# Start-up projection of the first pair on the tensor engine, and the order of the last pair's layer-norm tail on the vector engine

A Trainium2 kernel in raw Bass, reviewed for correctness before it was run.

## The reference

~~~python
import numpy as np
import jax
import jax.numpy as jnp
def _softmax(x, axis=-1):
    return jax.nn.softmax(x, axis=axis)
def _gelu(x):
    return jax.nn.gelu(x, approximate=True)
def _silu(x):
    return jax.nn.silu(x)
def _sigmoid(x):
    return jax.nn.sigmoid(x)
def _layernorm(x, axis=-1, eps=1e-05):
    m = jnp.mean(x, axis=axis, keepdims=True)
    v = jnp.var(x, axis=axis, keepdims=True)
    return (x - m) / jnp.sqrt(v + eps)
def _scatter_add(tgt, idx, src, axis=0):
    return tgt.at[idx].add(src)
def _segment_sum(src, seg, n):
    return jax.ops.segment_sum(src, seg, n)
kernel_name = 'mk_adj_resnorm_d1_adj_r2_788ee5'
def setup_inputs(seed: int=0):
    np.random.seed(seed)
    _w = jnp.asarray
    def _rec_inputs():
        import jax
        import jax.numpy as jnp
        _gk = jax.random.key(seed)
        x = -0.0002422 + 1 * jax.random.normal(jax.random.fold_in(_gk, 1), (32, 256, 512), jnp.float32)
        _a = jax.random.bernoulli(jax.random.fold_in(_gk, 2), 0.0625, (32, 256, 256))
        adj = _a.astype(jnp.int32)
        return (x, adj)
    x, adj = _rec_inputs()
    def _L0_gnn_setup():
        import jax, jax.numpy as jnp
        import numpy as np
        IN_DIM = 512
        OUT_DIM = 512
        BATCH = 128
        NUM_OBJS = 100
        key = jax.random.key(seed)
        k1, k2, k3, k4, k5 = jax.random.split(key, 5)
        stdv = 1.0 / np.sqrt(OUT_DIM)
        feature = jax.random.normal(k1, (BATCH, NUM_OBJS, IN_DIM), dtype=jnp.float32)
        graph = jax.random.randint(k2, (BATCH, NUM_OBJS, NUM_OBJS), 0, 2, dtype=jnp.int32)
        weight = jax.random.uniform(k3, (IN_DIM, OUT_DIM), dtype=jnp.float32, minval=-stdv, maxval=stdv)
        wq = jax.random.uniform(k4, (IN_DIM, OUT_DIM), dtype=jnp.float32, minval=-stdv, maxval=stdv)
        wk = jax.random.uniform(k5, (IN_DIM, OUT_DIM), dtype=jnp.float32, minval=-stdv, maxval=stdv)
        return {'feature': feature, 'graph': graph, 'weight': weight, 'wq': wq, 'wk': wk}
    _L0_gnn_all = _L0_gnn_setup()
    _L0_gnn_in = {k: v for k, v in _L0_gnn_all.items() if k in ('weight', 'wq', 'wk')}
    del _L0_gnn_all
    return {'x': x, 'adj': adj, 'L0_gnn_weight': _L0_gnn_in['weight'], 'L0_gnn_wq': _L0_gnn_in['wq'], 'L0_gnn_wk': _L0_gnn_in['wk']}
def reference(x, adj, L0_gnn_weight, L0_gnn_wq, L0_gnn_wk):
    import jax
    import jax.numpy as jnp
    def _L0_gnn_ref(feature, graph, weight, wq, wk):
        import jax, jax.numpy as jnp
        import numpy as np
        IN_DIM = 512
        OUT_DIM = 512
        BATCH = 128
        NUM_OBJS = 100
        output = jnp.einsum('bni,io->bno', feature, weight)
        q = jnp.einsum('bni,io->bno', feature, wq)
        k = jnp.einsum('bni,io->bno', feature, wk)
        alpha = jnp.einsum('bno,bmo->bnm', q, k)
        alpha = jnp.maximum(alpha, 0.0) * (graph != 0).astype(alpha.dtype)
        alpha = jax.nn.softmax(alpha, axis=1)
        return jnp.einsum('bnm,bmo->bno', alpha, output)
    x = _layernorm(x + _L0_gnn_ref(x, adj, L0_gnn_weight, L0_gnn_wq, L0_gnn_wk), axis=-1)
    return x
_drawn_inputs = setup_inputs
def setup_inputs(seed=0):
    import zlib
    import numpy as np
    out = dict(_drawn_inputs(seed))
    spreads = {}
    factors = {}
    for name, (base, spread) in spreads.items():
        noise = np.random.default_rng([zlib.crc32(name.encode()), seed]).standard_normal(out[name].shape)
        drawn = base * np.exp(spread * noise) if base else spread * noise
        out[name] = jnp.asarray(drawn.astype(out[name].dtype))
    for name, factor in factors.items():
        out[name] = (out[name] * factor).astype(out[name].dtype)
    return out
~~~

## The kernel before

This version passed the check below.

~~~python
from contextlib import ExitStack
import concourse.bass as bass
from concourse import mybir
ALU = mybir.AluOpType
ACT = mybir.ActivationFunctionType
F32 = mybir.dt.float32
F32R = mybir.dt.float32r
I32 = mybir.dt.int32
P = 128
EPS = 1e-5
def gnn_resnorm(nc: bass.Bass, x, x_t, adj_t, w, wq_t, wk_t, out):
    B, N, D = x.shape
    PAIRS = B // 2
    K = D // P
    M = N // P
    R = 2 * M
    assert D == 512 and 2 * N == 512 and PAIRS % 2 == 0 and PAIRS >= 4 and K == R
    x_rows = x.rearrange("(a b) (t q) d -> a q (b t) d", b=2, q=P)
    out_rows = out.rearrange("(a b) (t q) d -> a q (b t) d", b=2, q=P)
    w_rows = w.rearrange("(k q) o -> q k o", q=P)
    wq_rows = wq_t.rearrange("(k q) j -> q k j", q=P)
    wk_rows = wk_t.rearrange("(k q) i -> q k i", q=P)
    with ExitStack() as ctx:
        def sb(name, shape, dt=F32):
            return ctx.enter_context(nc.sbuf_tensor(name, shape, dt))
        def bank(name):
            return ctx.enter_context(nc.psum_tensor(name, [P, 512], F32))
        def sem(name):
            return ctx.enter_context(nc.semaphore(name))
        xt = sb("xt", [P, 2, K, 2 * N])
        xt_hi = sb("xt_hi", [P, 2, K, 2 * N], F32R)
        xt_lo = sb("xt_lo", [P, 2, K, 2 * N], F32R)
        xn = sb("xn", [P, 2, R, D])
        adj = sb("adj", [P, 2, R, N], I32)
        y = sb("y", [P, 2, R, D])
        t_hi = sb("t_hi", [P, K, 2 * N], F32R)
        t_lo = sb("t_lo", [P, K, 2 * N], F32R)
        v_hi = sb("v_hi", [P, R, D], F32R)
        v_lo = sb("v_lo", [P, R, D], F32R)
        neg_scores = sb("neg_scores", [P, R, N])
        expd = sb("expd", [P, R, N])
        p_hi = sb("p_hi", [P, R, N], F32R)
        p_lo = sb("p_lo", [P, R, N], F32R)
        neg_max = sb("neg_max", [P, R])
        exp_sum = sb("exp_sum", [P, R])
        inv_sum = sb("inv_sum", [P, R])
        y_sum = sb("y_sum", [P, R])
        neg_mean = sb("neg_mean", [P, R])
        square_sum = sb("square_sum", [P, R])
        squares = sb("squares", [P, R, D])
        var_eps = sb("var_eps", [P, R])
        rstd = sb("rstd", [P, R])
        minus_half = sb("minus_half", [P, R])
        g_hi = sb("g_hi", [P, K, D], F32R)
        g_lo = sb("g_lo", [P, K, D], F32R)
        w_hi = sb("w_hi", [P, K, D], F32R)
        w_lo = sb("w_lo", [P, K, D], F32R)
        wk_hi = sb("wk_hi", [P, K, D], F32R)
        wk_lo = sb("wk_lo", [P, K, D], F32R)
        wk_raw = sb("wk_raw", [P, K, D])
        w_raw, wq_raw = y[:, 0], y[:, 1]
        wq_hi, wq_lo = t_hi, t_lo
        t_bank = [bank(f"t_bank{i}") for i in range(2)]
        o_bank = [bank(f"o_bank{i}") for i in range(2)]
        s_bank = [bank(f"s_bank{i}") for i in range(2)]
        v_bank = [bank(f"v_bank{i}") for i in range(2)]
        v0_bank, g_bank = v_bank + t_bank, s_bank + o_bank
        x0_loaded = [sem(f"x0_loaded{k}") for k in range(K)]
        w_loaded = [sem(f"w_loaded{k}") for k in range(K)]
        wq_loaded, wk_loaded = sem("wq_loaded"), sem("wk_loaded")
        xt_loaded = [sem(f"xt_loaded{s}") for s in range(2)]
        xn_loaded = [sem(f"xn_loaded{s}") for s in range(2)]
        adj_loaded = [sem(f"adj_loaded{s}") for s in range(2)]
        y_stored = [sem(f"y_stored{s}") for s in range(2)]
        w_hi_ready, w_lo_ready = sem("w_hi_ready"), sem("w_lo_ready")
        qk_hi_ready, qk_lo_ready = sem("qk_hi_ready"), sem("qk_lo_ready")
        g_filled, g_hi_ready, g_lo_ready = sem("g_filled"), sem("g_hi_ready"), sem("g_lo_ready")
        xt_hi_ready, xt_lo_ready = sem("xt_hi_ready"), sem("xt_lo_ready")
        t_filled, t_hi_ready, t_lo_ready = sem("t_filled"), sem("t_hi_ready"), sem("t_lo_ready")
        v_filled, v_hi_ready, v_lo_ready = sem("v_filled"), sem("v_hi_ready"), sem("v_lo_ready")
        s_filled, o_filled = sem("s_filled"), sem("o_filled")
        masked, max_ready, exp_ready = sem("masked"), sem("max_ready"), sem("exp_ready")
        inv_ready, p_hi_ready, p_lo_ready = sem("inv_ready"), sem("p_hi_ready"), sem("p_lo_ready")
        added, mean_ready, squared = sem("added"), sem("mean_ready"), sem("squared")
        half_ready, var_ready, rstd_ready, normed = (
            sem("half_ready"), sem("var_ready"), sem("rstd_ready"), sem("normed"))
        x_chunks = [(0,), (1, 2), (3,), ()]
        block = ctx.enter_context(nc.Block())
        @block.sync
        def _(sp):
            def load_xt(p, slot):
                sp.dma_start(xt[:, slot], x_t[p].rearrange("q (k n) -> q k n", k=K)).then_inc(xt_loaded[slot], 16)
            def load_adj(p, slot):
                sp.dma_start(adj[:, slot], adj_t[p].rearrange("q (r n) -> q r n", r=R)).then_inc(adj_loaded[slot], 16)
            def load_xn(p, slot):
                sp.dma_start(xn[:, slot], x_rows[p]).then_inc(xn_loaded[slot], 16)
            def store(p, slot):
                sp.wait_ge(normed, R * p + R)
                sp.dma_start(out_rows[p], y[:, slot]).then_inc(y_stored[slot], 16)
            def step(p, slot, turn, more=2):
                if more >= 2:
                    sp.wait_ge(xt_lo_ready, K * p + K)
                    load_xt(p + 2, slot)
                if more >= 1:
                    sp.wait_ge(added, R * p)
                    load_xn(p + 1, 1 - slot)
                if more >= 2:
                    sp.wait_ge(masked, 2 * p + 2)
                    load_adj(p + 2, slot)
                store(p - 1, 1 - slot)
            x0 = x_t[0].rearrange("q (k n) -> q k n", k=K)
            for k in range(K):
                sp.dma_start(xt[:, 0, k], x0[:, k]).then_inc(x0_loaded[k], 16)
                sp.dma_start(w_raw[:, k], w_rows[:, k]).then_inc(w_loaded[k], 16)
            sp.dma_start(wq_raw, wq_rows).then_inc(wq_loaded, 16)
            sp.dma_start(wk_raw[:], wk_rows).then_inc(wk_loaded, 16)
            load_xt(1, 1)
            load_adj(0, 0)
            load_xn(0, 0)
            load_adj(1, 1)
            sp.wait_ge(xt_lo_ready, K)
            load_xt(2, 0)
            load_xn(1, 1)
            sp.wait_ge(masked, 2)
            load_adj(2, 0)
            with sp.Fori(0, PAIRS // 2 - 2) as i:
                step(2 * i + 1, 1, i)
                step(2 * i + 2, 0, i + 1)
            for p in range(PAIRS - 3, PAIRS):
                step(p, p % 2, p // 2, more=PAIRS - 1 - p)
            for r in range(R):
                sp.wait_ge(normed, R * (PAIRS - 1) + r + 1)
                sp.dma_start(out_rows[PAIRS - 1][:, r], y[:, 1, r]).then_inc(y_stored[1], 16)
            sp.wait_ge(y_stored[0], 16 * (PAIRS // 2))
            sp.wait_ge(y_stored[1], 16 * (PAIRS // 2 - 1 + R))
        @block.tensor
        def _(pe):
            def add_chunk(dst, a, b, first, last):
                nc.tensor.matmul(dst, a[0], b[0], start=first, stop=False)
                nc.tensor.matmul(dst, a[0], b[1], start=False, stop=False)
                return nc.tensor.matmul(dst, a[1], b[0], start=False, stop=last)
            def g_chunk(j, k):
                cols = slice(j * P, (j + 1) * P)
                return add_chunk(g_bank[j][:], (wq_hi[:, k, cols], wq_lo[:, k, cols]),
                                 (wk_hi[:, k], wk_lo[:, k]), k == 0, k == K - 1)
            def t_chunk(i, k, slot):
                cols = slice(i * P, (i + 1) * P)
                return add_chunk(t_bank[i % 2][:], (g_hi[:, k, cols], g_lo[:, k, cols]),
                                 (xt_hi[:, slot, k], xt_lo[:, slot, k]), k == 0, k == K - 1)
            def s_chunk(g, m, k, slot):
                rows, cols = slice(g * N + m * P, g * N + (m + 1) * P), slice(g * N, (g + 1) * N)
                return add_chunk(s_bank[g][:, m * N:(m + 1) * N],
                                 (xt_hi[:, slot, k, rows], xt_lo[:, slot, k, rows]),
                                 (t_hi[:, k, cols], t_lo[:, k, cols]), k == 0, k == K - 1)
            def v_chunk(r, k, slot, banks=2 * v_bank):
                rows = slice(r * P, (r + 1) * P)
                return add_chunk(banks[r][:], (xt_hi[:, slot, k, rows], xt_lo[:, slot, k, rows]),
                                 (w_hi[:, k], w_lo[:, k]), k == 0, k == K - 1)
            def o_chunk(g, n, m):
                rows, t = slice(n * P, (n + 1) * P), g * M + m
                return add_chunk(o_bank[n % 2][:], (p_hi[:, t, rows], p_lo[:, t, rows]),
                                 (v_hi[:, t], v_lo[:, t]), m == 0, m == M - 1)
            def fill_first_v():
                for k in range(K):
                    pe.wait_ge(xt_lo_ready, k + 1)
                    pe.wait_ge(w_lo_ready, k + 1)
                    for r in range(R):
                        last = v_chunk(r, k, 0, v0_bank)
                        if k == K - 1:
                            last.then_inc(v_filled, 1)
            def fill_g():
                for k in range(K):
                    pe.wait_ge(qk_lo_ready, 2 * k + 2)
                    for j in range(2):
                        last = g_chunk(j, k)
                        if k == K - 1:
                            last.then_inc(g_filled, 1)
                for j in range(2, K):
                    for k in range(K):
                        last = g_chunk(j, k)
                    last.then_inc(g_filled, 1)
            def fill_t(p, slot, first=False):
                if not first:
                    pe.wait_ge(xt_lo_ready, K * p + K)
                for i in range(K):
                    if i >= 2:
                        pe.wait_ge(t_lo_ready, K * p + i - 1)
                    for k in range(K):
                        if first and i == 0:
                            pe.wait_ge(g_lo_ready, k + 1)
                        last = t_chunk(i, k, slot)
                    last.then_inc(t_filled, 1)
            def fill_s(p, slot, first=False):
                if not first:
                    pe.wait_ge(t_lo_ready, K * p + K)
                for g in range(2):
                    for m in range(M):
                        for k in range(K):
                            if first and g == 0 and m == 0:
                                pe.wait_ge(t_lo_ready, k + 1)
                            last = s_chunk(g, m, k, slot)
                    last.then_inc(s_filled, 1)
            def fill_v(p, slot):
                for r in range(R):
                    pe.wait_ge(v_lo_ready, R * p + r - 1)
                    for k in range(K):
                        last = v_chunk(r, k, slot)
                    last.then_inc(v_filled, 1)
            def fill_o(p, first=False):
                for g in range(2):
                    if first and g == 0:
                        pe.wait_ge(p_lo_ready, R)
                    elif g == 0:
                        pe.wait_ge(p_lo_ready, R * p + M)
                    elif not first:
                        pe.wait_ge(v_lo_ready, R * p + R)
                    for n in range(M):
                        if g == 1:
                            pe.wait_ge(added, R * p + g * M + n - 1)
                        for m in range(M):
                            last = o_chunk(g, n, m)
                        last.then_inc(o_filled, 1)
            def step(p, slot, turn, first=False):
                fill_t(p, slot)
                fill_o(p - 1, first)
                fill_s(p, slot)
                fill_v(p, slot)
            fill_first_v()
            fill_g()
            fill_t(0, 0, first=True)
            fill_s(0, 0, first=True)
            step(1, 1, 0, first=True)
            step(2, 0, 1)
            with pe.Fori(1, PAIRS // 2 - 1) as i:
                step(2 * i + 1, 1, i)
                step(2 * i + 2, 0, i + 1)
            step(PAIRS - 1, 1, PAIRS // 2 - 1)
            fill_o(PAIRS - 1)
        @block.scalar
        def _(act):
            def split_x(p, slot, k):
                nc.scalar.copy(xt_hi[:, slot, k], xt[:, slot, k]).then_inc(xt_hi_ready, 1)
            def split_next_x(p, slot, turn, k):
                if k == 0:
                    act.wait_ge(xt_loaded[slot], 16 * turn + 16)
                    act.wait_ge(v_filled, R * p - R)
                split_x(p, slot, k)
            def split_v(p, r, banks=2 * v_bank):
                act.wait_ge(v_filled, R * p + r + 1)
                nc.scalar.copy(v_hi[:, r], banks[r][:]).then_inc(v_hi_ready, 1)
            def split_t(p, i):
                act.wait_ge(t_filled, K * p + i + 1)
                nc.scalar.copy(t_hi[:, i], t_bank[i % 2][:]).then_inc(t_hi_ready, 1)
            def exponent(p, r):
                act.wait_ge(max_ready, R * p + r + 1)
                nc.scalar.activation(expd[:, r], neg_scores[:, r], ACT.Exp, bias=neg_max[:, r:r + 1],
                                     scale=-1.0, accum_out=exp_sum[:, r:r + 1]).then_inc(exp_ready, 1)
            def split_p(p, r):
                if r == 0:
                    act.wait_ge(inv_ready, p + 1)
                nc.scalar.activation(p_hi[:, r], expd[:, r], ACT.Copy,
                                     scale=inv_sum[:, r:r + 1]).then_inc(p_hi_ready, 1)
            def centred_squares(p, slot, r, by_tile=False):
                if by_tile:
                    act.wait_ge(mean_ready, p + 1 + r)
                elif r == 0:
                    act.wait_ge(mean_ready, p + 1)
                nc.scalar.activation(squares[:, r], y[:, slot, r], ACT.Square, bias=neg_mean[:, r:r + 1],
                                     accum_out=square_sum[:, r:r + 1]).then_inc(squared, 1)
            def step(p, slot, turn, more=True, softmax_0=False):
                for i in range(K):
                    split_t(p, i)
                    if softmax_0 and i == 0:
                        for r in range(R):
                            split_p(0, r)
                    if more:
                        for k in x_chunks[i]:
                            split_next_x(p + 1, 1 - slot, turn, k)
                for r in range(R):
                    centred_squares(p - 1, 1 - slot, r)
                exponent(p, 0)
                exponent(p, 1)
                split_v(p, 0)
                exponent(p, 2)
                exponent(p, 3)
                split_v(p, 1)
                split_p(p, 0)
                split_p(p, 1)
                split_v(p, 2)
                split_p(p, 2)
                split_p(p, 3)
                split_v(p, 3)
            for k in range(K):
                act.wait_ge(x0_loaded[k], 16)
                split_x(0, 0, k)
                act.wait_ge(w_loaded[k], 16)
                nc.scalar.copy(w_hi[:, k], w_raw[:, k]).then_inc(w_hi_ready, 1)
            act.wait_ge(wq_loaded, 16)
            act.wait_ge(wk_loaded, 16)
            for k in range(K):
                nc.scalar.copy(wq_hi[:, k], wq_raw[:, k]).then_inc(qk_hi_ready, 1)
                nc.scalar.copy(wk_hi[:, k], wk_raw[:, k]).then_inc(qk_hi_ready, 1)
            for r in range(R):
                split_v(0, r, v0_bank)
            for j in range(K):
                act.wait_ge(g_filled, j + 1)
                nc.scalar.mul(g_hi[:, j], g_bank[j][:], -1.0).then_inc(g_hi_ready, 1)
            for i in range(K):
                split_t(0, i)
                if i == 0:
                    act.wait_ge(xt_loaded[1], 16)
                split_x(1, 1, i)
            for r in range(R):
                exponent(0, r)
            step(1, 1, 0, softmax_0=True)
            step(2, 0, 1)
            with act.Fori(1, PAIRS // 2 - 1) as i:
                step(2 * i + 1, 1, i)
                step(2 * i + 2, 0, i + 1)
            step(PAIRS - 1, 1, PAIRS // 2 - 1, more=False)
            for r in range(R):
                centred_squares(PAIRS - 1, 1, r, by_tile=True)
        @block.vector
        def _(dve):
            def rest(dst, whole, hi):
                return nc.vector.tensor_tensor(dst, whole, hi.bitcast(F32), ALU.subtract)
            def split_x(p, slot, k):
                dve.wait_ge(xt_hi_ready, K * p + k + 1)
                rest(xt_lo[:, slot, k], xt[:, slot, k], xt_hi[:, slot, k]).then_inc(xt_lo_ready, 1)
            def split_t(p, i):
                dve.wait_ge(t_hi_ready, K * p + i + 1)
                rest(t_lo[:, i], t_bank[i % 2][:], t_hi[:, i]).then_inc(t_lo_ready, 1)
            def split_v(p, r, banks=2 * v_bank):
                dve.wait_ge(v_hi_ready, R * p + r + 1)
                rest(v_lo[:, r], banks[r][:], v_hi[:, r]).then_inc(v_lo_ready, 1)
            def mask(p, slot, turn, g):
                if g == 0:
                    dve.wait_ge(adj_loaded[slot], 16 * turn + 16)
                dve.wait_ge(s_filled, 2 * p + g + 1)
                nc.vector.scalar_tensor_tensor(
                    out=neg_scores[:, g * M:(g + 1) * M], in0=adj[:, slot, g * M:(g + 1) * M], scalar=0.0,
                    in1=s_bank[g][:].rearrange("q (m n) -> q m n", m=M), op0=ALU.not_equal,
                    op1=ALU.mult).then_inc(masked, 1)
            def relu_max(p, r):
                dve.wait_ge(masked, 2 * p + r // M + 1)
                nc.vector.tensor_scalar(neg_scores[:, r], neg_scores[:, r], 0.0, None, ALU.min, ALU.min,
                                        accum_out=neg_max[:, r:r + 1]).then_inc(max_ready, 1)
            def invert(p):
                dve.wait_ge(exp_ready, R * p + R)
                nc.vector.reciprocal(inv_sum[:], exp_sum[:]).then_inc(inv_ready, 1)
            def split_p(p, r):
                if r == 0:
                    dve.wait_ge(inv_ready, p + 1)
                dve.wait_ge(p_hi_ready, R * p + r + 1)
                nc.vector.scalar_tensor_tensor(
                    out=p_lo[:, r], in0=expd[:, r], scalar=inv_sum[:, r:r + 1],
                    in1=p_hi[:, r].bitcast(F32), op0=ALU.mult, op1=ALU.subtract).then_inc(p_lo_ready, 1)
            def residual(p, slot, turn, r, first):
                if r == 0:
                    dve.wait_ge(xn_loaded[slot], 16 * turn + 16)
                    if not first:
                        dve.wait_ge(y_stored[slot], 16 * turn)
                dve.wait_ge(o_filled, R * p + r + 1)
                nc.vector.scalar_tensor_tensor(
                    out=y[:, slot, r], in0=o_bank[r % 2][:], scalar=1.0, in1=xn[:, slot, r], op0=ALU.mult,
                    op1=ALU.add, accum_out=y_sum[:, r:r + 1]).then_inc(added, 1)
            def means(p):
                dve.wait_ge(added, R * p + R)
                nc.vector.tensor_scalar_mul(neg_mean[:], y_sum[:], -1.0 / D).then_inc(mean_ready, 1)
            def variances(p):
                dve.wait_ge(squared, R * p + R)
                nc.vector.tensor_scalar(var_eps[:], square_sum[:], 1.0 / D, EPS, ALU.mult,
                                        ALU.add).then_inc(var_ready, 1)
            def normalise(p, slot, r):
                if r == 0:
                    dve.wait_ge(rstd_ready, p + 1)
                nc.vector.tensor_scalar(y[:, slot, r], y[:, slot, r], neg_mean[:, r:r + 1], rstd[:, r:r + 1],
                                        ALU.add, ALU.mult).then_inc(normed, 1)
            def finish(p, slot, turn, first=False):
                for r in range(R):
                    residual(p, slot, turn, r, first)
                means(p)
            def step(p, slot, turn, first=False, more=True, softmax_0=False):
                before = turn if slot == 1 else turn - 1
                for i in range(K):
                    split_t(p, i)
                    if softmax_0 and i == 0:
                        invert(0)
                        for r in range(R):
                            split_p(0, r)
                    if more:
                        for k in x_chunks[i]:
                            split_x(p + 1, 1 - slot, k)
                finish(p - 1, 1 - slot, before, first)
                mask(p, slot, turn, 0)
                relu_max(p, 0)
                relu_max(p, 1)
                mask(p, slot, turn, 1)
                relu_max(p, 2)
                relu_max(p, 3)
                variances(p - 1)
                split_v(p, 0)
                normalise(p - 1, 1 - slot, 0)
                normalise(p - 1, 1 - slot, 1)
                split_v(p, 1)
                invert(p)
                normalise(p - 1, 1 - slot, 2)
                normalise(p - 1, 1 - slot, 3)
                split_v(p, 2)
                for r in range(R):
                    split_p(p, r)
                split_v(p, 3)
            for k in range(K):
                split_x(0, 0, k)
                dve.wait_ge(w_hi_ready, k + 1)
                rest(w_lo[:, k], w_raw[:, k], w_hi[:, k]).then_inc(w_lo_ready, 1)
            for k in range(K):
                dve.wait_ge(qk_hi_ready, 2 * k + 2)
                rest(wq_lo[:, k], wq_raw[:, k], wq_hi[:, k]).then_inc(qk_lo_ready, 1)
                rest(wk_lo[:, k], wk_raw[:, k], wk_hi[:, k]).then_inc(qk_lo_ready, 1)
            for r in range(R):
                split_v(0, r, v0_bank)
            for j in range(K):
                dve.wait_ge(g_hi_ready, j + 1)
                nc.vector.scalar_tensor_tensor(
                    out=g_lo[:, j], in0=g_bank[j][:], scalar=-1.0, in1=g_hi[:, j].bitcast(F32),
                    op0=ALU.mult, op1=ALU.subtract).then_inc(g_lo_ready, 1)
            for i in range(K):
                split_t(0, i)
                split_x(1, 1, i)
            for g in range(2):
                mask(0, 0, 0, g)
                for r in range(g * M, (g + 1) * M):
                    relu_max(0, r)
            step(1, 1, 0, first=True, softmax_0=True)
            step(2, 0, 1, first=True)
            with dve.Fori(1, PAIRS // 2 - 1) as i:
                step(2 * i + 1, 1, i)
                step(2 * i + 2, 0, i + 1)
            step(PAIRS - 1, 1, PAIRS // 2 - 1, more=False)
            def mean_of(r):
                dve.wait_ge(added, R * (PAIRS - 1) + r + 1)
                nc.vector.tensor_scalar_mul(neg_mean[:, r:r + 1], y_sum[:, r:r + 1],
                                            -1.0 / D).then_inc(mean_ready, 1)
            def variance_of(r):
                dve.wait_ge(squared, R * (PAIRS - 1) + r + 1)
                nc.vector.tensor_scalar(var_eps[:, r:r + 1], square_sum[:, r:r + 1], 1.0 / D, EPS, ALU.mult,
                                        ALU.add).then_inc(var_ready, 1)
            def normalise_last(r):
                dve.wait_ge(rstd_ready, PAIRS + r)
                nc.vector.tensor_scalar(y[:, 1, r], y[:, 1, r], neg_mean[:, r:r + 1], rstd[:, r:r + 1],
                                        ALU.add, ALU.mult).then_inc(normed, 1)
            for r in range(R):
                residual(PAIRS - 1, 1, PAIRS // 2 - 1, r, False)
                mean_of(r)
                if r >= 1:
                    variance_of(r - 1)
                if r >= 3:
                    normalise_last(r - 3)
            variance_of(R - 1)
            for r in range(R - 3, R):
                normalise_last(r)
        @block.gpsimd
        def _(pool):
            nc.gpsimd.memset(minus_half[:], -0.5).then_inc(half_ready, 1)
            pool.wait_ge(half_ready, 1)
            with pool.Fori(0, PAIRS - 1) as p:
                pool.wait_ge(var_ready, p + 1)
                nc.gpsimd.tensor_tensor(rstd[:], var_eps[:], minus_half[:], ALU.pow).then_inc(rstd_ready, 1)
            for r in range(R):
                pool.wait_ge(var_ready, PAIRS + r)
                nc.gpsimd.tensor_tensor(rstd[:, r:r + 1], var_eps[:, r:r + 1], minus_half[:, r:r + 1],
                                        ALU.pow).then_inc(rstd_ready, 1)
def kernel(x, adj, L0_gnn_weight, L0_gnn_wq, L0_gnn_wk):
    import numpy as np
    from concourse import bacc
    from concourse.bass_utils import run_bass_kernel_spmd
    x, adj = np.asarray(x), np.asarray(adj)
    B, N, D = x.shape
    arrays = {
        "x": np.ascontiguousarray(x),
        "x_t": np.ascontiguousarray(
            x.reshape(B // 2, 2, N, D // P, P).transpose(0, 4, 3, 1, 2)).reshape(B // 2, P, -1),
        "adj_t": np.ascontiguousarray(
            adj.reshape(B // 2, 2, N, N // P, P).transpose(0, 4, 1, 3, 2)).reshape(B // 2, P, -1),
        "w": np.ascontiguousarray(L0_gnn_weight),
        "wq_t": np.ascontiguousarray(np.asarray(L0_gnn_wq).T),
        "wk_t": np.ascontiguousarray(np.asarray(L0_gnn_wk).T),
    }
    nc = bacc.Bacc("TRN2", target_bir_lowering=False, num_devices=1)
    args = [nc.dram_tensor(f"in_{name}", a.shape, mybir.dt.from_np(a.dtype), kind="ExternalInput").ap()
            for name, a in arrays.items()]
    out = nc.dram_tensor("out", x.shape, F32, kind="ExternalOutput").ap()
    gnn_resnorm(nc, *args, out)
    r = run_bass_kernel_spmd(nc, [{f"in_{name}": a for name, a in arrays.items()}], core_ids=[0])
    return r.results[0]["out"]
~~~

## The change

The first pair's V projection is split so that the tensor engine can begin the hi×hi products as soon as the scalar engine has written the high parts of x and w. The two cross products, hi×lo and lo×hi, follow once the vector engine has produced the low parts. At the other end, tiles 0 and 1 of the last pair are normalised one turn earlier, so their stores can start sooner. The `banks` argument of `v_chunk` goes away because only the steady-state path still calls it.

~~~diff
--- before.py
+++ after.py
@@ -151,24 +151,31 @@
                 rows, cols = slice(g * N + m * P, g * N + (m + 1) * P), slice(g * N, (g + 1) * N)
                 return add_chunk(s_bank[g][:, m * N:(m + 1) * N],
                                  (xt_hi[:, slot, k, rows], xt_lo[:, slot, k, rows]),
                                  (t_hi[:, k, cols], t_lo[:, k, cols]), k == 0, k == K - 1)
-            def v_chunk(r, k, slot, banks=2 * v_bank):
+            def v_chunk(r, k, slot):
                 rows = slice(r * P, (r + 1) * P)
-                return add_chunk(banks[r][:], (xt_hi[:, slot, k, rows], xt_lo[:, slot, k, rows]),
+                return add_chunk(v_bank[r % 2][:], (xt_hi[:, slot, k, rows], xt_lo[:, slot, k, rows]),
                                  (w_hi[:, k], w_lo[:, k]), k == 0, k == K - 1)
             def o_chunk(g, n, m):
                 rows, t = slice(n * P, (n + 1) * P), g * M + m
                 return add_chunk(o_bank[n % 2][:], (p_hi[:, t, rows], p_lo[:, t, rows]),
                                  (v_hi[:, t], v_lo[:, t]), m == 0, m == M - 1)
             def fill_first_v():
                 for k in range(K):
-                    pe.wait_ge(xt_lo_ready, k + 1)
-                    pe.wait_ge(w_lo_ready, k + 1)
-                    for r in range(R):
-                        last = v_chunk(r, k, 0, v0_bank)
-                        if k == K - 1:
-                            last.then_inc(v_filled, 1)
+                    for parts, x_ready, w_ready in (
+                            (((xt_hi, w_hi),), xt_hi_ready, w_hi_ready),
+                            (((xt_hi, w_lo), (xt_lo, w_hi)), xt_lo_ready, w_lo_ready)):
+                        pe.wait_ge(x_ready, k + 1)
+                        pe.wait_ge(w_ready, k + 1)
+                        for r in range(R):
+                            for left, right in parts:
+                                last = nc.tensor.matmul(
+                                    v0_bank[r][:], left[:, 0, k, r * P:(r + 1) * P], right[:, k],
+                                    start=(k == 0 and right is w_hi and left is xt_hi),
+                                    stop=(k == K - 1 and left is xt_lo))
+                            if k == K - 1 and left is xt_lo:
+                                last.then_inc(v_filled, 1)
             def fill_g():
                 for k in range(K):
                     pe.wait_ge(qk_lo_ready, 2 * k + 2)
                     for j in range(2):
@@ -454,13 +461,13 @@
                 residual(PAIRS - 1, 1, PAIRS // 2 - 1, r, False)
                 mean_of(r)
                 if r >= 1:
                     variance_of(r - 1)
-                if r >= 3:
-                    normalise_last(r - 3)
+                if r >= 2:
+                    normalise_last(r - 2)
             variance_of(R - 1)
-            for r in range(R - 3, R):
-                normalise_last(r)
+            normalise_last(R - 2)
+            normalise_last(R - 1)
         @block.gpsimd
         def _(pool):
             nc.gpsimd.memset(minus_half[:], -0.5).then_inc(half_ready, 1)
             pool.wait_ge(half_ready, 1)
~~~

## The check

The check is the build for the chip, then a run in the instruction-level simulator with its race detector on. The run must end, and the outputs must be finite and agree with the reference within bounds. The ways it can end:

A. it passes
B. a data race: two accesses to the same memory (SBUF, PSUM or DRAM) that nothing orders, a PSUM bank conflict among them
C. a semaphore race: a wait that different increments can meet, or an increment or clear that is not ordered with a wait and can change what the wait sees
D. deadlock or hang: instructions wait on each other for ever, whether the build finds the cycle, the simulator stops, or the run times out
E. NaN or inf turns up in an output or on the way
F. wrong values: finite, but they differ from the reference by more than the check allows
G. a read of memory that was never written or still holds another tile's data, or an access out of bounds
H. the build refuses the kernel: no space, an operand or instruction that the hardware rules do not allow, or a check of the builder such as low-precision accumulation
I. the chip stops the program with an error

## The review, before the run

**First V fill: operands.** The first pass of each k reads `xt_hi[:, 0, k]` and `w_hi[:, k]` after `xt_hi_ready >= k + 1` and `w_hi_ready >= k + 1`. The scalar engine alone raises both, one per k, on the copies that write those slices. The second pass adds `w_lo` and `xt_lo` after `xt_lo_ready` and `w_lo_ready` reach k + 1, which the vector engine raises on the matching subtractions. Every operand is therefore covered by a wait on its producer. The scalar engine may be writing slice k+1 meanwhile, but those bytes are disjoint.

**Accumulation flags.** `start` holds only for k = 0 with `xt_hi` and `w_hi`, so each bank gets one start, on its first matmul. The pair (`xt_lo`, `w_hi`) at k = 0 is excluded by `left is xt_hi`. `stop` holds only for `xt_lo` at k = 3, the last matmul of each bank. The identity tests compare the same tensor objects that the tuples hold. Four groups are open at once, but in four distinct banks (`v_bank + t_bank`), so no start clears another group's bits.

**Numerics.** Per bank the order is still hh, hl, lh for each k, so the sums are the same as before.

**`v_filled` count.** The increment requires `k == K - 1 and left is xt_lo`. After the inner loop `left` is `xt_hi` in the first pass and `xt_lo` in the second. That gives one increment per r, four in total, each on that bank's last matmul. The readers' `v_filled >= r + 1` therefore opens the right bank.

**Bank reuse.** `fill_g` uses `s_bank + o_bank`. `fill_t(0)` reuses `t_bank` only after `g_lo_ready`, which the vector engine raises after its reads of all four V banks. The scalar engine's reads come before those through `v_hi_ready`.

**Reuse of `xt_hi` slot 0.** The write for pair 2 follows `split_t(1, 0)`, so it waits for `t_filled >= 5`. PE reaches that only after `fill_s(0)`, so the early hi×hi reads are long past.

**`v_chunk`.** `v_bank[r % 2]` equals the old `(2 * v_bank)[r]`. The scalar and vector versions of `split_v` keep their own `banks` argument.

**Start-up progress.** The scalar and vector splits do not wait on PE, so the finer waits cannot form a cycle.

**Tail: counts.** With PAIRS = 16, fifteen `var_ready` and fifteen `rstd_ready` increments precede the tail, and `variance_of(r)` takes `var_ready` to 16 + r. The pool engine waits for `PAIRS + r` and raises `rstd_ready` to 16 + r, which is the wait in `normalise_last(r)`.

**Tail: order.** Turn 2 issues `variance_of(1)` and then `normalise_last(0)`; variance 0 went out in turn 1. Turn 3 issues `variance_of(2)` and then `normalise_last(1)`. Then come `variance_of(3)`, normalise 2 and normalise 3. Each variance precedes its normalise, and all four tiles are covered once, in order. The stores' `normed` waits of 60 + r + 1 therefore match tiles 0 to 3.

**Tail: deadlock.** `normalise_last(0)` now blocks the vector engine before `residual(3)`. It needs only `squared` and `rstd` for tile 0, which depend on `mean_of(0)`, already issued. PE's last output fill needs `added >= 62`, met by residuals 0 and 1. There is no cycle.

**Tail: races.** The in-place write of `y[:, 1, r]` follows the scalar engine's square, because `variance_of(r)` waited on `squared`. That wait also orders `neg_mean[:, r]` through `mean_ready`. The pool engine writes column r+1 of `rstd` while column r is read, and those bytes are disjoint.

The place that deserves least trust is the flag and increment logic in `fill_first_v`, where object identity decides `start`, `stop` and `v_filled`. It comes out right for every k and r.

A 95%, B 1.5%, C 0.5%, D 1%, E 0.3%, F 0.8%, G 0.3%, H 0.5%, I 0.1%

Forecast: A

## The result

The version passed the check.

## Which parts matter

Each of these was run through the same check:

- the change without its part at lines 155 to 157 (from `def v_chunk(r, k, slot, banks=2 * v_bank):`) of the kernel before: passed the check
- the change without its part at lines 458 to 462 (from `if r >= 3:`) of the kernel before: passed the check

## Why

**Early hi×hi products.** `fill_first_v` no longer waits for the low parts before its first matmul, so the hi operands need their own order. The first tuple supplies it: `(((xt_hi, w_hi),), xt_hi_ready, w_hi_ready)`. `pe.wait_ge(x_ready, k + 1)` and its twin for `w_ready` stand before the matmuls of that k. ACT alone raises both semaphores, once per k, on the copies that write the slices. The second tuple waits on `xt_lo_ready` and `w_lo_ready`, which DVE raises on its subtractions. Keeping only the low waits, and placing them before the second pass alone, would have been a slip: the hi pass of k would then have run with nothing ordering it after ACT's copies of slice k. Low waits before both passes would still have been safe, since DVE raises them after waiting for those copies, but the hi products would not have started early.

**One start per bank.** Four groups are open together, one in each bank of `v_bank + t_bank`. The Trainium skill, "PSUM — Partial Sum Buffer", states that a matmul carrying the first flag clears the written-bits of its own 2 KiB bank in the quadrants it writes, so separate banks do not disturb each other. Inside a bank, `start=(k == 0 and right is w_hi and left is xt_hi)` is true once. Without `left is xt_hi` it would also be true for (`xt_lo`, `w_hi`) at k = 0, which comes third, and the first two products of k = 0 would be overwritten. The order per bank stays hi·hi, hi·lo, lo·hi, as in `add_chunk`, so the sums keep their order.

**The count on `v_filled`.** After the loop over `parts`, `left` is `xt_hi` in the first pass and `xt_lo` in the second. `if k == K - 1 and left is xt_lo:` therefore gives four increments, each on the last matmul of its bank. Those four open `split_v` (`act.wait_ge(v_filled, R * p + r + 1)`). They also meet `act.wait_ge(v_filled, R * p - R)` for p = 2, which asks for 4 before ACT rewrites slot 0 of `xt_hi`. Without the test on `left`, the first pass at k = 3 would also have raised it, and ACT could have read banks still missing cross products.

**Bank reuse.** `t_bank` is next written by `fill_t(0, 0, first=True)`, after `pe.wait_ge(g_lo_ready, k + 1)`. DVE issues its `g_lo` work after all four `split_v(0, r, v0_bank)`, each of which waited for ACT's read.

**`v_chunk`.** `v_bank[r % 2]` names the same bank as `(2 * v_bank)[r]`. The run with the old form kept passed as well.

**The tail.** Turn 2 runs `variance_of(1)` and `normalise_last(0)`; turn 3 runs `variance_of(2)` and `normalise_last(1)`; then come `variance_of(3)` and tiles 2 and 3. With PAIRS = 16, variance r brings `var_ready` to 16 + r, gpsimd answers with `rstd_ready` 16 + r, and `normalise_last(r)` waits for that value. `dve.wait_ge(squared, R * (PAIRS - 1) + r + 1)` puts the in-place write of `y[:, 1, r]` after ACT's read. In code order `normalise_last(0)` stands before `residual` of tile 3, but all that it needs from DVE, directly or through ACT and gpsimd, was issued earlier, and PE's last fill needs `added` at 62, which tiles 0 and 1 reach. A normalise placed before its own variance in the DVE stream would wait for ever. Keeping the old closing loop `range(R - 3, R)` would normalise tile 1 twice. The run with the old tail kept passed too.

**Not settled.** Both part-removed runs kept the new `fill_first_v`; it was not taken out alone, though the kernel before ran the old one and passed. The slips above were not run. No timing is shown, so any gain is open.

## On a chip

The simulator pass leaves open whether the float32r hi and lo products round on a chip as they do in the simulator, and whether the earlier hi×hi matmuls and earlier normalise save any time; nothing shown settles either. The DVE reading its own recent `neg_mean` and `y` results is a hazard on a chip according to the Trainium skill, "VectorE: DVE Perf Modes", but the code orders those reads by waits on `added`, `squared` and `rstd_ready`.

## The review in hindsight

The forecast was right. Two steps decided it. The first was working out the value of `left` after the inner loop in each pass, which gave "one increment per r, four in total, each on that bank's last matmul". The second was listing the tail turn by turn and matching `PAIRS + r` on both sides.

The review sent the reuse of `xt_hi` slot 0 through `t_filled >= 5`. That argument holds, and it is the one that covers every read of the slot by pair 0. `act.wait_ge(v_filled, R * p - R)` asks for p = 2 for exactly the four increments the changed code raises, but it covers the V reads alone: `fill_t(0, 0, first=True)` and `fill_s(0, 0, first=True)` read slot 0 after those increments. Naming that wait would still have tied the new count to a second reader.

## What to carry to other kernels

When a matmul accumulation is split into passes that wait on different producers, check that each pass waits for every operand it newly reads, that, where each accumulation group has a bank to itself and uses the start flag, the flag is true on the first matmul of each accumulation group and on no other matmul of it, and that the completion increment, if it is put on a matmul, sits on the last matmul of the last pass or on a later matmul. The Trainium skill's PSUM page says that a first-flag matmul issued while another group is open in the same bank and quadrant makes that group's next matmul overwrite rather than add, with no error. When work is moved earlier in one engine's stream, list the stream turn by turn and check that everything the moved wait needs from that stream, directly or through other engines, was issued before it, and that each tile is still handled once.
